# A change to a kernel

A Trainium2 kernel in raw Bass. Each change is traced through the code before it is run; then its result is given, and at the end why.

## The inputs

From the reference program:

~~~python
kernel_name = 'mk_flamingo_gated_d4_seqx_r8_1e69f1'
~~~

The reference program's inputs, by name, type and shape:

~~~text
x: float32 [16, 128, 128]
ctx_1024: float32 [16, 128, 128]
mask_BxS2_if1: int32 [16, 128]
mask_BxSxS2_if1: int32 [16, 128, 128]
mask_BxS2_bk1: bool [16, 128]
g_xattn: float32 [4]
g_ffn: float32 [4]
L0_xattn_Wq: float32 [128, 128]
L0_xattn_bq: float32 [128]
L0_xattn_Wk: float32 [128, 128]
L0_xattn_bk: float32 [128]
L0_xattn_Wv: float32 [128, 128]
L0_xattn_bv: float32 [128]
L0_xattn_Wo: float32 [128, 128]
L0_xattn_bo: float32 [128]
L0_ffn_gate_w: float32 [128, 8]
L0_ffn_bias: float32 [8]
L0_ffn_up_w: float32 [8, 128, 512]
L0_ffn_up_b: float32 [8, 512]
L0_ffn_down_w: float32 [8, 512, 128]
L0_ffn_down_b: float32 [8, 128]
L0_ffn_sw_up: float32 [128, 512]
L0_ffn_sb_up: float32 [512]
L0_ffn_sw_down: float32 [512, 128]
L0_ffn_sb_down: float32 [128]
L1_xattn_Wq: float32 [128, 128]
L1_xattn_bq: float32 [128]
L1_xattn_Wk: float32 [128, 128]
L1_xattn_bk: float32 [128]
L1_xattn_Wv: float32 [128, 128]
L1_xattn_bv: float32 [128]
L1_xattn_Wo: float32 [128, 128]
L1_xattn_bo: float32 [128]
L1_ffn_ln_gamma: float32 [128]
L1_ffn_ln_beta: float32 [128]
L1_ffn_fc1_q: int32 [128, 512]
L1_ffn_fc1_scales: float32 [1, 512]
L1_ffn_fc1_bias: float32 [512]
L1_ffn_fc2_q: int32 [512, 128]
L1_ffn_fc2_scales: float32 [4, 128]
L1_ffn_fc2_bias: float32 [128]
L2_xattn_Wq: float32 [128, 128]
L2_xattn_Wk: float32 [128, 128]
L2_xattn_Wv: float32 [128, 128]
L2_xattn_Wo: float32 [128, 128]
L2_ffn_w_gate: float32 [384, 128]
L2_ffn_w_up: float32 [384, 128]
L2_ffn_w_down: float32 [128, 384]
L3_xattn_Wq: float32 [128, 128]
L3_xattn_Wk: float32 [128, 128]
L3_xattn_Wv: float32 [128, 128]
L3_xattn_Wo: float32 [128, 128]
L3_ffn_rhs: float32 [128, 128]
~~~

## The kernel

This version passes the check below. Parts that the changes do not touch are left out, as marked.

~~~python
from contextlib import ExitStack
import numpy as np
import concourse.bass as bass
from concourse import mybir
F32 = mybir.dt.float32
F16 = mybir.dt.float16
I32 = mybir.dt.int32
U8 = mybir.dt.uint8
ACT = mybir.ActivationFunctionType
ALU = mybir.AluOpType
AX = mybir.AxisListType
ABSMAX = bass.bass_isa.ReduceOp.absmax
P = 128
NB = 16
NL = 4
NH = 16
DK = 8
NC = 4
CT = 512
BC = NB // NC
NG = 4
NE = 9
NI = 4
BIG = 32768.0
MASK_ROW, MAX_ROW = 3, 7
ROUND = 12582912.0
EPS = 1e-5
R_GATES, R_GBIAS, R_PRIO, R_BV, R_BO = 0, 8, 16, 24, 536
R_B2, R_S2, R_N = 1048, 1176, 1688
# ... lines 30 to 39 stand in the diff
    return UNITS * L, NB * L, NC * L
class SelfOrder:
    def __init__(self, engine, sem):
        self.engine, self.sem, self.n, self.base = engine, sem, 0, 0
    def __call__(self, ins):
        self.n += 1
        ins.then_inc(self.sem, 1)
        self.engine.wait_ge(self.sem, self.base + self.n)
# ... lines 48 to 53 left out
def flamingo(nc, a, out):
    with ExitStack() as ctx:
        def sb(name, shape, dt=F32):
            return ctx.enter_context(nc.sbuf_tensor(name, shape, dt))
        def sem(name):
            return ctx.enter_context(nc.semaphore(name))
        def sems(name, n=NL):
            return [sem(f"{name}{i}") for i in range(n)]
        bank = [ctx.enter_context(nc.psum_tensor(f"bank{i}", [P, CT], F32)) for i in range(8)]
        X = sb("X", [P, NB, P])
        XN = sb("XN", [P, NB, P])
        XT = sb("XT", [P, 2, NB, P], F16)
        XTH, XTL = XT[:, 0], XT[:, 1]
        XT32 = XT[:].rearrange("p s b t -> p (s b t)").bitcast(F32)
        CTH = sb("CTH", [P, NB, P], F16)
        CTL = sb("CTL", [P, NB, P], F16)
# ... lines 70 to 76 stand in the diff
        COLS = sb("COLS", [P, C_N])
        DB = sb("DB", [NE, P])
# ... lines 79 to 85 stand in the diff
        ID = sb("ID", [P, P])
        IDH = sb("IDH", [P, P], F16)
        IDB = sb("IDB", [P, P], F16)
        MV = sb("MV", [P, NB, 2])
        ST6 = sb("ST6", [P, NB, 6])
        RSTD = sb("RSTD", [P, NB])
# ... lines 92 to 97 stand in the diff
        AMR = sb("AMR", [P, A_N])
        SC = sb("SC", [P, A_N])
        DS = sb("DS", [P, A_N])
        SMALL = sb("SMALL", [P, 320])
        GWH = sb("GWH", [P, 8], F16)
        GWL = sb("GWL", [P, 8], F16)
# ... lines 104 to 107 left out
        DK_ = sb("DK_", [P, 8])
        HS = sb("HS", [P, 2, NE])
        EXPERTS = sb("EXPERTS", [P, NE, NI + 1])
        EXPERT = sb("EXPERT", [P, 2, NI + 1])
        TG = sb("TG", [P, 8])
# ... lines 113 to 115 left out
        MKH = sb("MKH", [NB, 2, P], F16)
# ... lines 117 to 120 left out
        def region(at, n, dt=F32):
            v = REGION[:, at:at + n]
            return v if dt == F32 else v.bitcast(dt)
        UPH = region(0, 2304, F16).rearrange("p (e i) -> p e i", e=NE)
        UPL = region(2304, 2304, F16).rearrange("p (e i) -> p e i", e=NE)
        DNH = region(4608, 2304, F16).rearrange("p (e i) -> p e i", e=NE)
        DNL = region(6912, 2304, F16).rearrange("p (e i) -> p e i", e=NE)
        G = region(9216, 4096).rearrange("p (s i t) -> p s i t", s=2, i=NI)
        GH = region(13312, 2048, F16).rearrange("p (s i t) -> p s i t", s=2, i=NI)
        GL = region(15360, 2048, F16).rearrange("p (s i t) -> p s i t", s=2, i=NI)
        ACC = region(17408, 2048).rearrange("p (b h) -> p b h", b=NB)
        W9T = region(9216, 1024)
        UPRAW = region(9216, 4608).rearrange("p (e i) -> p e i", e=NE)
        DNRAW = region(13824, 4608).rearrange("p (e i) -> p e i", e=NE)
# ... lines 135 to 142 stand in the diff
        RQ = region(128, 128)
        RQH = region(256, 64, F16)
        RQT = region(320, 64, F16)
        RSG = region(384, 128)
# ... lines 147 to 153 stand in the diff
        qscr = nc.dram_tensor("qscr", (NC, P, NG * CT), F16, kind="Internal").ap()
        mscr = nc.dram_tensor("mscr", (2, NC, CT), F16, kind="Internal").ap()
        ld_w, ld_ctx, ld_x, ld_small, ld_wo, ld_moe, ld_l2 = (
            sem(n) for n in ("ld_w", "ld_ctx", "ld_x", "ld_small", "ld_wo", "ld_moe", "ld_l2"))
        ld_mask, ld_fc, ld_rhs = sem("ld_mask"), sem("ld_fc"), sem("ld_rhs")
        scr_init, mask_put, mask_rows = sem("scr_init"), sem("mask_put"), sem("mask_rows")
        ident = sem("ident")
        am_local, am_all, scales = sem("am_local"), sem("am_all"), sem("scales")
        tanh_done = sem("tanh_done")
        ctx_hi, ctx_lo, w_hi, w_lo = sem("ctx_hi"), sem("ctx_lo"), sem("w_hi"), sem("w_lo")
        moe_hi, moe_lo = sem("moe_hi"), sem("moe_lo")
        mask_ready = sem("mask_ready")
        l2_deq, l2_tr, l2_cp = sem("l2_deq"), sem("l2_tr"), sem("l2_cp")
        kp_mm, kp_sum, kp_lo = sem("kp_mm"), sem("kp_sum"), sem("kp_lo")
        kp_put = sems("kp_put", 2)
        v_mm, v_out, v_ones = sem("v_mm"), sem("v_out"), sem("v_ones")
        xn_ready, xt_mm, xt_hi, xt_lo = (sems(n, 9) for n in ("xn_ready", "xt_mm", "xt_hi", "xt_lo"))
        q_mm, q_sum, q_lo, q_put = sem("q_mm"), sem("q_sum"), sem("q_lo"), sem("q_put")
        stack_in, max_in = sems("stack_in", 4), sems("max_in", 2)
# ... lines 173 to 179 stand in the diff
            sem(n) for n in ("gl_mm", "sig_done", "w9_ready", "w9t_mm", "w9t_cp", "bias_mm", "acc_init"))
        lg_ready, gh_done, l2_norm = sem("lg_ready"), sem("gh_done"), sem("l2_norm")
        up_mm, gelu_done, split_done, dn_mm, comb_done = (
            sem(n) for n in ("up_mm", "gelu_done", "split_done", "dn_mm", "comb_done"))
        moe_done = sem("moe_done")
        fc_ready, h_sum, f1_mm, silu_done, f2_mm, f2_out = (
            sem(n) for n in ("fc_ready", "h_sum", "f1_mm", "silu_done", "f2_mm", "f2_out"))
        gm_part, gm_all = sem("gm_part"), sem("gm_all")
        gu_mm, gu_cp, gq_done, gate_r, sig2, o_q, d_mm, d_out = (
            sem(n) for n in ("gu_mm", "gu_cp", "gq_done", "gate_r", "sig2", "o_q", "d_mm", "d_out"))
        r_q, r_mm, r_cp, z_mm, z_out, stored = (
            sem(n) for n in ("r_q", "r_mm", "r_cp", "z_mm", "z_out", "stored"))
        expert_cp = sem("expert_cp")
        dve_self, pool_self = sem("dve_self"), sem("pool_self")
        block = ctx.enter_context(nc.Block())
        @block.sync
        def _(sp):
            sp.dma_start(WRAW, a["watt"]).then_inc(ld_w, 16)
            sp.dma_start(CRAW, a["ctx_t"]).then_inc(ld_ctx, 16)
# ... lines 199 to 201 left out
            sp.dma_start(X[:], a["x"]).then_inc(ld_x, 16)
# ... lines 203 to 206 left out
            sp.dma_start(WO[:], a["wo"]).then_inc(ld_wo, 16)
            def put_parts(scr, chunk, slot, parts, done):
                dst = scr[chunk].rearrange("(m r) (g t) -> r m g t", r=4, g=NG)
                for row, part in enumerate(parts):
                    sp.dma_start(dst[row], part[:, slot, :]).then_inc(done, 16)
# ... lines 212 to 218 left out
            for L in range(NL):
                units0, batches0, chunks0 = earlier(L)
# ... lines 221 to 229 left out
                def load(c, i):
                    cols = slice(P * i, P * (i + 1))
                    for side, src in enumerate((kscr[L * NC + c], qscr[c])):
                        sp.dma_start(STK[:, side, i, :].rearrange("p (g t) -> p g t", g=NG),
                                     src.rearrange("p (g t) -> p g t", g=NG)[:, :, cols]
                                     ).then_inc(stack_in[i], 16)
                def put_max(b, i):
                    sp.wait_ge(nm_lo, batches0 + b + 1)
                    for part in range(2):
                        dst = STK[MAX_ROW + 4 * part:P:32, 1, i % 4, :].rearrange("p (g t) -> p g t", g=NG)
                        sp.dma_start(dst, NHL[:, i % 2, part, :]).then_inc(max_in[i % 2], 16)
# ... lines 241 to 243 left out
                with sp.Fori(0, NC - 1) as c:
                    for i in range(BC):
                        put_max(4 * c + (i + 1), i + 1)
                        sp.wait_ge(st_done, units0 + 16 * c + 4 * (i + 1))
# ... lines 248 to 256 left out
        def _(pool):
            order = SelfOrder(pool, pool_self)
            for scr, name, n in ((qscr, "q_const", 4 * NC), (kscr, "k_const", 4 * NL * NC)):
                dst = scr.rearrange("c (j i r) t -> r (c j) i t", j=4, r=4)[3]
                pool.dma_start(dst, a[name].rearrange("(o r) t -> o r t", o=1).to_broadcast((n, DK, NG * CT))
# ... lines 262 to 264 left out
            order(pool.memset(ID[:], 0.0))
            order(pool.affine_select(out=ID[:], in_=ID[:], compare_op=ALU.not_equal, fill=1.0, base=0,
                                     pattern=[[-1, P]], channel_multiplier=1))
            pool.tensor_copy(IDH[:], ID[:]).then_inc(ident, 1)
            pool.tensor_scalar(IDB[:], ID[:], BIG, 1.0, ALU.mult, ALU.mult).then_inc(ident, 1)
# ... lines 270 to 275 stand in the diff
            pool.wait_ge(mask_ready, 2)
            pool.wait_ge(scr_init, 32)
            pool.dma_start(mscr.rearrange("i c (b t) -> (c b) i t", b=BC), MKH[:]).then_inc(mask_put, 16)
            pool.wait_ge(mask_put, 16)
            for i, L in enumerate((1, 3)):
                for c in range(NC):
                    dst = kscr[L * NC + c].rearrange("(j r) (g t) -> r j g t", r=32, g=NG)[MASK_ROW]
                    src = mscr[i:i + 1, c:c + 1, :].to_broadcast((4, NG, CT))
                    pool.dma_start(dst, src).then_inc(mask_rows, 16)
            def residual_bias(L):
                pool.wait_ge(xn_ready[2 * L], NB)
                gbo = SMALL[:, 192:320]
                order(pool.tensor_scalar(gbo, ROWS[:, R_BO + P * L:R_BO + P * (L + 1)], TG[:, L:L + 1], 1.0,
                                         ALU.mult, ALU.mult))
                pool.tensor_tensor(X[:], X[:], gbo.rearrange("p (o d) -> p o d", o=1).to_broadcast((P, NB, P)),
# ... lines 291 to 295 left out
            pool.dma_start(FC2I, a["fc2_q"]).then_inc(ld_fc, 16)
            pool.dma_start(MRAW, a["mask2"]).then_inc(ld_fc, 16)
            residual_bias(1)
            pool.wait_ge(ld_fc, 48)
            pool.tensor_scalar(FC1[:], FC1I, -128.0, None, ALU.add).then_inc(fc_ready, 1)
# ... lines 301 to 307 stand in the diff
                pool.partition_all_reduce(SCAL[:, 8 + i:9 + i], SCAL[:, i:i + 1], P, ABSMAX).then_inc(gm_all, 1)
        @block.tensor
        def _(pe):
            def product3(dst, wh, wl, xh, xl, start=True, stop=True):
                pe.matmul(dst, wh, xh, start=start, stop=False)
                pe.matmul(dst, wh, xl, start=False, stop=False)
                return pe.matmul(dst, wl, xh, start=False, stop=stop)
            def norm_transposes(i, src, stage=6):
                for c in range(NC):
# ... lines 317 to 319 left out
                    for b in range(BC):
                        mm = pe.transpose(bank[stage + c % 2][:, P * b:P * (b + 1)], src[:, BC * c + b, :], ID[:])
                    mm.then_inc(xt_mm[i], 1)
            pe.wait_ge(ident, 2)
            pe.wait_ge(l2_deq, 1)
            for m in range(9):
                if m >= 8:
                    pe.wait_ge(l2_cp, 1)
                mm = pe.transpose(bank[6 + m // 4 % 2][:, P * (m % 4):P * (m % 4 + 1)],
                                  L2Q[:, P * m:P * (m + 1)], ID[:])
                if m % 4 == 3 or m == 8:
                    mm.then_inc(l2_tr, 1)
            pe.wait_ge(w_lo, 9)
            pe.wait_ge(ctx_lo, NC)
            def keys(c):
                for L in range(NL):
                    if live(0, 4 * c + (L - 2), 99):
# ... lines 337 to 340 left out
            with pe.Fori(1, NC) as c:
                keys(c)
            def some_values(it):
                for u in range(2):
                    if live(1, it, 99):
                        pe.wait_ge(v_out, 2 * it + (u - 1))
                    b = 2 * it + u
# ... lines 348 to 350 left out
            with pe.Fori(1, NB // 2) as it:
                some_values(it)
            def attention(L):
                units0, batches0, chunks0 = earlier(L)
                norm_transposes(2 * L, XN)
                for c in range(NC):
                    pe.wait_ge(xt_lo[2 * L], c + 1)
                    if c >= 2:
                        pe.wait_ge(q_sum, chunks0 + c - 1)
# ... lines 360 to 371 stand in the diff
                        cols = slice(P * g, P * (g + 1))
                        if L == 2:
                            pe.matmul(dst[:, cols], IDB[:], MB[:, b, :], start=True, stop=False)
# ... lines 375 to 386 stand in the diff
                        cols = slice(P * g, P * (g + 1))
                        if L == 2:
                            pe.matmul(dst[:, cols], MB[:, b, :], IDB[:], start=True, stop=False)
# ... lines 390 to 438 stand in the diff
                pe.wait_ge(xt_lo[1], NC)
                for b in range(NB):
                    mm = product3(bank[0][:, 8 * b:8 * b + 8], XTH[:, b, :], XTL[:, b, :], GWH[:], GWL[:])
                mm.then_inc(gl_mm, 1)
                pe.wait_ge(w9_ready, 1)
                for c in range(NC):
                    if c >= 2:
                        pe.wait_ge(w9t_cp, c - 1)
                    for b in range(BC):
                        mm = pe.transpose(bank[6 + c % 2][0:NE, P * b:P * (b + 1)], W9[:, BC * c + b, :], ID[:])
                    mm.then_inc(w9t_mm, 1)
# ... lines 450 to 452 left out
                    for b in range(BC):
                        mm = pe.matmul(bank[4 + c % 2][:, P * b:P * (b + 1)],
                                       W9T[0:NE, CT * (c % 2) + P * b:CT * (c % 2) + P * (b + 1)], DB[:],
                                       start=True, stop=True)
                    mm.then_inc(bias_mm, 1)
                def up(e, n, c):
                    for i in range(NI):
                        if live(1, n, 99):
# ... lines 461 to 464 left out
                def down(e, n, c):
# ... lines 466 to 470 left out
                    for t in range(BC):
                        tok = slice(P * t, P * (t + 1))
                        for i in range(NI):
                            w = slice(P * i, P * (i + 1))
                            mm = product3(bank[4 + s][:, tok], GH[:, s, i, tok], GL[:, s, i, tok],
                                          DNH[:, e, w], DNL[:, e, w], start=i == 0, stop=i == NI - 1)
                    mm.then_inc(dn_mm, 1)
# ... lines 478 to 504 left out
            def second(c):
# ... lines 506 to 508 left out
                for t in range(BC):
                    for i in range(NI):
                        mm = pe.matmul(bank[4 + c % 2][:, P * t:P * (t + 1)], G[:, c % 2, i, P * t:P * (t + 1)],
                                       FC2[:, i, :], start=i == 0, stop=i == NI - 1)
                mm.then_inc(f2_mm, 1)
            def fixed_point_mlp():
# ... lines 515 to 525 left out
                for b in range(NB):
                    if b >= 2:
                        pe.wait_ge(d_out, b - 1)
                    for i in range(3):
                        mm = pe.matmul(bank[4 + b % 2][:, 0:P], GT[:, i, P * b:P * (b + 1)], WL2T[:, 6 + i, :],
                                       start=i == 0, stop=i == 2)
                    mm.then_inc(d_mm, 1)
            def int8_product():
                pe.wait_ge(r_q, 1)
                pe.transpose(bank[0][:].bitcast(F16)[:, 0:P], RQH, IDH[:]).then_inc(r_mm, 1)
                pe.matmul(bank[1][:, 0:P], SCAL[:, 20:21].to_broadcast((P, P)), ID[:], start=True, stop=True
                          ).then_inc(r_mm, 1)
                for c in range(NC):
# ... lines 539 to 541 left out
                    for b in range(BC):
                        mm = pe.transpose(bank[6 + c % 2][:].bitcast(F16)[:, P * b:P * (b + 1)], XQH[:, BC * c + b, :], IDH[:])
                    mm.then_inc(xt_mm[7], 1)
# ... lines 545 to 559 left out
        def _(act):
            act.wait_ge(scales, 1)
            for c in range(NC):
                act.activation(CTH[:, BC * c:BC * (c + 1), :].rearrange("p b t -> p (b t)"), CRAW[:, CT * c:CT * (c + 1)],
                               ACT.Identity, scale=SC[:, A_CTX:A_CTX + 1]).then_inc(ctx_hi, 1)
            for m in range(9):
                mats = slice(m, m + 1) if m < 8 else slice(8, 12)
                act.activation(WAH[:, mats, :], WRAW[:, mats, :], ACT.Identity, scale=SC[:, m:m + 1]).then_inc(w_hi, 1)
            act.wait_ge(ld_small, 48)
            act.activation(TG[:], ROWS[:, R_GATES:R_GATES + 8], ACT.Tanh).then_inc(tanh_done, 1)
            for i in range(3):
# ... lines 571 to 573 left out
                act.copy(WL2T[:, m:m + n, :].rearrange("p m o -> p (m o)"), bank[6 + i % 2][:, 0:P * n]).then_inc(l2_cp, 1)
            def key_sums(c):
                for L in range(NL):
                    act.wait_ge(kp_mm, 4 * c + (L + 1))
                    if live(0, 4 * c + (L - 2), 99):
                        act.wait_ge(kp_lo, 4 * c + (L - 1))
                    act.activation(PJ[:, L % 2, :], bank[L % 2][:], ACT.Identity, bias=COLS[:, C_BK + L:C_BK + L + 1],
                                   scale=DK_[:, L:L + 1]).then_inc(kp_sum, 1)
            key_sums(0)
            with act.Fori(1, NC) as c:
                key_sums(c)
            act.wait_ge(scales, 2)
            act.activation(GWH[:], COLS[:, C_GW:C_GW + 8], ACT.Identity, scale=SC[:, A_GW:A_GW + 1]).then_inc(moe_hi, 1)
            for e in range(NE):
                act.activation(UPH[:, e, :], UPRAW[:, e, :], ACT.Identity, scale=SC[:, A_UP + e:A_UP + e + 1]
                               ).then_inc(moe_hi, 1)
                act.activation(DNH[:, e, :], DNRAW[:, e, :], ACT.Identity, scale=SC[:, A_DN + e:A_DN + e + 1]
                               ).then_inc(moe_hi, 1)
            def norm_hi(i):
                for c in range(NC):
                    act.wait_ge(xt_mm[i], c + 1)
                    act.copy(XTH[:, BC * c:BC * (c + 1), :].rearrange("p b t -> p (b t)"), bank[6 + c % 2][:]
                             ).then_inc(xt_hi[i], 1)
            def attention(L):
                units0, batches0, chunks0 = earlier(L)
                norm_hi(2 * L)
                for c in range(NC):
                    act.wait_ge(q_mm, chunks0 + c + 1)
                    if c >= 2:
# ... lines 603 to 638 stand in the diff
                act.activation(SIG[:], LG[:], ACT.Sigmoid).then_inc(sig_done, 1)
                for c in range(NC):
                    act.wait_ge(w9t_mm, c + 1)
                    if c >= 2:
                        act.wait_ge(bias_mm, c - 1)
                    act.copy(W9T[0:NE, CT * (c % 2):CT * (c % 2 + 1)], bank[6 + c % 2][0:NE, :]).then_inc(w9t_cp, 1)
                def turn(e, n0, slot):
                    act.copy(EXPERT[:, slot, :], EXPERTS[:, e, :]).then_inc(expert_cp, 1)
                    act.wait_ge(expert_cp, e + 1)
                    for c in range(NC):
                        n = n0 + c
                        for i in range(NI):
                            act.wait_ge(up_mm, n * 4 + (i + 1))
                            if live(2, n, 99):
                                act.wait_ge(split_done, n * 4 + (i - 7))
                            act.activation(G[:, c % 2, i, :], bank[i][:], ACT.Gelu, bias=EXPERT[:, slot, i:i + 1],
                                           scale=EXPERT[:, slot, NI:NI + 1]).then_inc(gelu_done, 1)
                turn(0, 0, 0)
                with act.Fori(0, NE // 2) as pair:
                    for slot in (1, 0):
                        e = 2 * pair + (2 - slot)
                        turn(e, e * 4, slot)
            def quantised_mlp():
                for c in range(NC):
# ... lines 663 to 665 left out
                    act.activation(H32[:, c % 2, :], bank[6 + c % 2][:], ACT.Identity, bias=COLS[:, C_BETA:C_BETA + 1],
                                   scale=COLS[:, C_GAMMA:C_GAMMA + 1]).then_inc(h_sum, 1)
                for c in range(NC):
                    for i in range(NI):
# ... lines 670 to 672 left out
                        act.activation(G[:, c % 2, i, :], bank[i][:], ACT.Silu, bias=COLS[:, C_B1 + i:C_B1 + i + 1],
                                       scale=COLS[:, C_S1 + i:C_S1 + i + 1]).then_inc(silu_done, 1)
            def fixed_point_mlp():
                for c in range(NC):
                    act.wait_ge(xt_mm[5], c + 1)
                    act.copy(XT32[:, CT * c:CT * (c + 1)], bank[6 + c % 2][:]).then_inc(xt_lo[5], 1)
                for m in range(6):
                    dst = GT if m < 3 else UT
                    for c in range(NC):
                        n = 4 * m + c
                        act.wait_ge(gu_mm, n + 1)
                        act.copy(dst[:, m % 3, CT * c:CT * (c + 1)], bank[n % 4][:]).then_inc(gu_cp, 1)
# ... lines 685 to 687 left out
            def int8_product():
                act.wait_ge(r_mm, 1)
                act.copy(RQT, bank[0][:].bitcast(F16)[:, 0:P]).then_inc(r_cp, 1)
# ... lines 691 to 703 left out
        def _(dve):
# ... lines 705 to 712 left out
            def low(dst, src, scale, hi):
                return dve.scalar_tensor_tensor(out=dst, in0=src, scalar=scale, in1=hi, op0=ALU.mult, op1=ALU.subtract)
# ... lines 715 to 720 left out
            dve.tensor_reduce(AM[:, A_CTX:A_CTX + 1], CRAW, AX.X, ALU.max, apply_absolute_value=True).then_inc(am_local, 1)
# ... lines 722 to 729 left out
            for m in range(9):
                mats = slice(m, m + 1) if m < 8 else slice(8, 12)
                dve.wait_ge(w_hi, m + 1)
                low(flat(WAL[:, mats, :]), flat(WRAW[:, mats, :]), SC[:, m:m + 1], flat(WAH[:, mats, :])).then_inc(w_lo, 1)
            dve.wait_ge(ld_mask, 32)
            dve.tensor_scalar(MKH[:, 0, :], MKI[:], 0.0, -BIG, ALU.is_equal, ALU.mult).then_inc(mask_ready, 1)
            dve.tensor_scalar(MKH[:, 1, :], MK8, 0.0, -BIG, ALU.is_equal, ALU.mult).then_inc(mask_ready, 1)
# ... lines 737 to 765 left out
            with dve.Fori(0, NB // 2) as it:
                for u in range(2):
                    dve.wait_ge(v_mm, 2 * it + (u + 1))
# ... lines 769 to 791 left out
            low(GWL[:], COLS[:, C_GW:C_GW + 8], SC[:, A_GW:A_GW + 1], GWH[:]).then_inc(moe_lo, 1)
            for e in range(NE):
                dve.wait_ge(moe_hi, 2 * e + 3)
                low(UPL[:, e, :], UPRAW[:, e, :], SC[:, A_UP + e:A_UP + e + 1], UPH[:, e, :]).then_inc(moe_lo, 1)
                low(DNL[:, e, :], DNRAW[:, e, :], SC[:, A_DN + e:A_DN + e + 1], DNH[:, e, :]).then_inc(moe_lo, 1)
            def stats(src, mv, batches):
# ... lines 798 to 800 left out
                for b in batches:
                    ins = dve.bn_aggr(mv[:, b, :], ST6[:, b, :])
                return ins
            def inverse_root(mv):
# ... lines 805 to 807 left out
                order(dve.tensor_scalar(y.bitcast(I32), y.bitcast(I32), -1.0, float(0x5F3759DF), ALU.mult, ALU.add))
# ... lines 809 to 812 left out
            def normalise(dst, src, mv, ready):
                for b in range(NB):
                    dve.tensor_scalar(dst[:, b, :], src[:, b, :], mv[:, b, 0:1], RSTD[:, b:b + 1],
# ... lines 816 to 819 left out
                    dve.tensor_tensor(flat(XTL[:, BC * c:BC * (c + 1), :]), bank[6 + c % 2][:],
                                      flat(XTH[:, BC * c:BC * (c + 1), :]), ALU.subtract).then_inc(xt_lo[i], 1)
            def attention(L):
                units0, batches0, chunks0 = earlier(L)
                inverse_root(MV)
# ... lines 825 to 831 stand in the diff
                norm_lo(2 * L)
                for c in range(NC):
                    s = c % 2
                    dve.wait_ge(q_sum, chunks0 + c + 1)
                    if c >= 2:
                        dve.wait_ge(q_put, 48 * chunks0 + 48 * (c - 1))
                    order(dve.tensor_copy(PJH[:, s, :], PJ[:, s, :]))
# ... lines 839 to 894 stand in the diff
                normalise(XN, X, MV, xn_ready[1])
                norm_lo(1)
                def each(ap, n=8):
                    return ap.rearrange("p (b o) -> p b o", o=1).to_broadcast((P, NB, n))
# ... lines 899 to 901 left out
                prio = ROWS[:, R_PRIO:R_PRIO + 8].rearrange("p (o e) -> p o e", o=1).to_broadcast((P, NB, 8))
                bias = ROWS[:, R_GBIAS:R_GBIAS + 8].rearrange("p (o e) -> p o e", o=1).to_broadcast((P, NB, 8))
# ... lines 904 to 910 left out
                for _ in range(2):
                    order(dve.tensor_reduce(m, lg, AX.X, ALU.max))
                    order(dve.tensor_tensor(key, lg, each(m), ALU.is_equal))
                    order(dve.tensor_tensor(key, key, prio, ALU.mult))
                    order(dve.tensor_reduce(m, key, AX.X, ALU.max))
                    order(dve.tensor_tensor(key, key, each(m), ALU.is_equal))
# ... lines 917 to 1010 left out
            def fixed_point_mlp():
                part = [0]
                def global_max(pieces):
# ... lines 1014 to 1016 left out
                    dve.tensor_reduce(SCAL[:, i:i + 1], SCAL[:, 16:16 + len(pieces)], AX.X, ALU.max).then_inc(gm_part, 1)
# ... lines 1018 to 1035 left out
                dve.tensor_reduce(SCAL[:, 1:2], SCAL[:, 16:19], AX.X, ALU.max).then_inc(gm_part, 1)
# ... lines 1037 to 1043 left out
                dve.tensor_reduce(SCAL[:, 2:3], SCAL[:, 16:19], AX.X, ALU.max).then_inc(gm_part, 1)
# ... lines 1045 to 1073 left out
            def int8_product():
# ... lines 1075 to 1094 left out
                dve.tensor_scalar(RSG, bank[1][:, 0:P], TG[:, 7:8], None, ALU.mult).then_inc(r_cp, 1)
                dve.wait_ge(r_cp, 2)
                for b in range(NB):
# ... lines 1098 to 1100 left out
                    dve.tensor_tensor(X[:, b, :], X[:, b, :], ON[:, b % 2, :], ALU.add).then_inc(z_out, 1)
            for put in kp_put:
                dve.wait_ge(put, 48 * NC * 2)
            dve.wait_ge(ld_x, 16)
# ... lines 1105 to 1114 left out
def _laid_out(x):
# ... lines 1116 to 1119 left out
    def w(L, name):
        v = np.asarray(x[f"L{L}_xattn_W{name}"])
        return v.T if t[L] else v
    def b(L, name):
        return np.asarray(x[f"L{L}_xattn_b{name}"]) if L < 2 else np.zeros(P, f)
    def row(*parts):
        return np.concatenate([np.asarray(p).reshape(-1) for p in parts]).reshape(1, -1)
    qk = [w(L, n)[:, perm] for n in "qk" for L in range(NL)]
    v = [w(L, "v") for L in range(NL)]
    up = np.concatenate([x["L0_ffn_up_w"], x["L0_ffn_sw_up"][None]])
    dn = np.concatenate([x["L0_ffn_down_w"], x["L0_ffn_sw_down"][None]])
    ub = np.concatenate([x["L0_ffn_up_b"], x["L0_ffn_sb_up"][None]])
    cols = ([b(L, "q")[perm] for L in range(NL)] + [b(L, "k")[perm] for L in range(NL)]
            + list(ub.reshape(NE * NI, P)) + list(x["L1_ffn_fc1_scales"].reshape(NI, P))
            + list(x["L1_ffn_fc1_bias"].reshape(NI, P)) + [x["L1_ffn_ln_gamma"], x["L1_ffn_ln_beta"]]
            + list(np.asarray(x["L0_ffn_gate_w"]).T))
    const = {side: np.zeros((DK, NG * CT), np.float16) for side in "qk"}
    const["q"][0] = BIG
    const["k"][1:3] = BIG
    return {
        "watt": np.stack(qk + v, 1),
        "ctx_t": x["ctx_1024"].transpose(2, 0, 1).reshape(P, NB * P),
        "x": x["x"].transpose(1, 0, 2),
        "cols": np.stack(cols, 1),
        "rows": row(x["g_xattn"], x["g_ffn"], x["L0_ffn_bias"], np.arange(8, 0, -1, dtype=f),
                    *[b(L, "v") for L in range(NL)], *[b(L, "o") for L in range(NL)],
                    x["L1_ffn_fc2_bias"], x["L1_ffn_fc2_scales"]),
        "down_b": np.concatenate([x["L0_ffn_down_b"], x["L0_ffn_sb_down"][None]]),
        "up_w": up.transpose(1, 0, 2),
# ... lines 1149 to 1155 stand in the diff
        "mask1": x["mask_BxS2_if1"],
        "mask2": x["mask_BxSxS2_if1"].transpose(1, 0, 2),
        "mask3": np.asarray(x["mask_BxS2_bk1"]).view(np.int32),
        "q_const": const["q"],
        "k_const": const["k"],
    }
def kernel(**inputs):
# ... lines 1163 to 1165 left out
    arrays = {k: np.ascontiguousarray(v) for k, v in _laid_out({k: np.asarray(v) for k, v in inputs.items()}).items()}
# ... lines 1167 to 1172 left out
~~~

## The check

Each version is built for the chip and then run in the instruction-level simulator with its race detector on. The run must end, and the outputs must be finite and agree with the reference within bounds. A version can fail by a data race, a semaphore race, a deadlock, NaN or inf, wrong values, a read of memory that it has not written, or a refusal by the build. The simulator fills memory that was never written with NaN and refuses most reads of bytes that still belong to an earlier tile.

## Change 1, to the kernel above

~~~diff
--- before.py
+++ after.py
@@ -30,10 +30,14 @@
 C_BQ, C_BK, C_UB, C_S1, C_B1, C_GAMMA, C_BETA, C_GW, C_N = 0, 4, 8, 44, 48, 52, 53, 54, 62
 A_Q, A_K, A_V, A_CTX, A_UP, A_DN, A_GW, A_UB, A_N = 0, 4, 8, 9, 10, 19, 28, 29, 38
 UNITS = NB * 4
+VA_N = NB * NL * NH * (DK + 1)
 ST_LAG, PV_LAG = 9, 10
 NT_LAG, L_LAG = 5, 6
-REC_LAG, ON_LAG, OT_LAG, Y_LAG, STAT_LAG = 13, 14, 16, 18, 19
+OC_LAG, T_LAG, REC_LAG, ON_LAG, OT_LAG, Y_LAG, STAT_LAG = 13, 15, 15, 16, 18, 19, 20
 STEPS = 4 * (NB - 1) + STAT_LAG + 1
+def due(n, lag):
+    b, off = divmod(n - lag, 4)
+    return b if off == 0 and 0 <= b < NB else None
 def live(lo, v, hi):
     return lo <= v < hi if isinstance(v, int) else True
 def earlier(L):
@@ -70,7 +74,8 @@
         WAH = sb("WAH", [P, 12, P], F16)
         WAL = sb("WAL", [P, 12, P], F16)
         WO = sb("WO", [P, NL, P])
-        VA = sb("VA", [P, NB, NL * NH, DK + 1])
+        VAF = sb("VAF", [P, VA_N + 32])
+        VA = VAF[:, 0:VA_N].rearrange("p (b h d) -> p b h d", b=NB, h=NL * NH)
         STK = sb("STK", [P, 2, 4, CT], F16)
         PR = sb("PR", [P, 4, CT])
         ROWS = sb("ROWS", [P, R_N])
@@ -79,7 +84,6 @@
         PJ = sb("PJ", [P, 2, CT])
         PJH = sb("PJH", [P, 2, CT], F16)
         PJL = sb("PJL", [P, 2, CT], F16)
-        MB = sb("MB", [P, NB, P], F16)
         FC1 = sb("FC1", [P, CT], F16)
         FC2 = sb("FC2", [P, NI, P])
         WL2T = sb("WL2T", [P, 9, P])
@@ -92,6 +96,7 @@
         NM = sb("NM", [P, 2, NH])
         NHL = sb("NHL", [NH, 2, 2, P], F16)
         REC = sb("REC", [P, 2, NH])
+        OC = sb("OC", [P, 2, CT])
         ON = sb("ON", [P, 2, P])
         OT = sb("OT", [P, 2, P])
         AM = sb("AM", [P, A_N])
@@ -135,8 +140,9 @@
         FC1I = region(0, 512, I32)
         FC2I = region(512, 512, I32)
         MRAW = region(1024, 2048, I32).rearrange("p (b k) -> p b k", b=NB)
-        XN2 = region(17408, 2048).rearrange("p (b h) -> p b h", b=NB)
+        XN2 = region(4096, 2048).rearrange("p (b h) -> p b h", b=NB)
         H32 = region(3072, 1024).rearrange("p (s t) -> p s t", s=2)
+        MB = region(18432, 1024, F16).rearrange("p (b k) -> p b k", b=NB)
         GT = region(0, 6144).rearrange("p (o t) -> p o t", o=3)
         UT = region(6144, 6144).rearrange("p (o t) -> p o t", o=3)
         TT = region(12288, 6144).rearrange("p (o t) -> p o t", o=3)
@@ -147,7 +153,7 @@
         XQH = region(1024, 1024, F16).rearrange("p (b h) -> p b h", b=NB)
         XQT = region(2048, 1024, F16).rearrange("p (b h) -> p b h", b=NB)
         WRAW = PR[:].rearrange("p s t -> p (s t)")[:, 0:12 * P].rearrange("p (m o) -> p m o", m=12)
-        CRAW = VA[:].rearrange("p b h d -> p (b h d)")[:, 0:NB * P]
+        CRAW = VAF[:, 0:NB * P]
         L2RAW = STK[:].rearrange("p a s t -> p (a s t)").bitcast(F32)[:, 0:9 * P]
         L2Q = PR[:].rearrange("p s t -> p (s t)")[:, 0:9 * P]
         kscr = nc.dram_tensor("kscr", (NL * NC, P, NG * CT), F16, kind="Internal").ap()
@@ -173,7 +179,8 @@
         s_done, max_done, nt_done, nm_hi, nm_lo = (
             sem(n) for n in ("s_done", "max_done", "nt_done", "nm_hi", "nm_lo"))
         st_done, exp_done, pv_done = sem("st_done"), sem("exp_done"), sem("pv_done")
-        rec_done, on_done, ot_done, ot_cp = (sem(n) for n in ("rec_done", "on_done", "ot_done", "ot_cp"))
+        oc_cp, t_mm, rec_done, on_done, ot_done, ot_cp = (
+            sem(n) for n in ("oc_cp", "t_mm", "rec_done", "on_done", "ot_done", "ot_cp"))
         y_done, x_done, xb_done, st6_done, mv_done = (
             sem(n) for n in ("y_done", "x_done", "xb_done", "st6_done", "mv_done"))
         gl_mm, sig_done, w9_ready, w9t_mm, w9t_cp, bias_mm, acc_init = (
@@ -270,6 +277,7 @@
             pool.wait_ge(am_local, 1)
             pool.partition_all_reduce(AMR[:, 0:A_UP], AM[:, 0:A_UP], P, ABSMAX).then_inc(am_all, 1)
             pool.wait_ge(ctx_lo, NC)
+            order(pool.memset(VAF[:, VA_N:], 0.0))
             pool.memset(VA[:, :, :, DK:DK + 1], 1.0).then_inc(v_ones, 1)
             pool.wait_ge(am_local, 2)
             pool.partition_all_reduce(AMR[:, A_UP:], AM[:, A_UP:], P, ABSMAX).then_inc(am_all, 1)
@@ -301,7 +309,7 @@
             order(pool.tensor_scalar(FC2[:].rearrange("p i o -> p (i o)"), FC2I, -128.0, None, ALU.add))
             order(pool.tensor_tensor(FC2[:].rearrange("p i o -> p (i o)"), FC2[:].rearrange("p i o -> p (i o)"),
                                      ROWS[:, R_S2:R_S2 + CT], ALU.mult))
-            order(pool.tensor_scalar(MB[:], MRAW, 0.0, -BIG, ALU.is_equal, ALU.mult))
+            order(pool.tensor_scalar(MB, MRAW, 0.0, -BIG, ALU.is_equal, ALU.mult))
             pool.memset(SCAL[:, 31:32], 0.0).then_inc(fc_ready, 1)
             for i in range(5):
                 pool.wait_ge(gm_part, i + 1)
@@ -360,12 +368,13 @@
                     product3(bank[4 + c % 2][:], WAH[:, L, :], WAL[:, L, :],
                              XTH[:, BC * c:BC * (c + 1), :], XTL[:, BC * c:BC * (c + 1), :]).then_inc(q_mm, 1)
                 pe.wait_ge(q_sum, chunks0 + NC)
-                def scores(n, k, b):
-                    j, slot = k % 4, k // 4 % 4
-                    dst = bank[k % 2]
+                def scores(n):
+                    b, j = divmod(n, 4)
+                    slot = b % 4
+                    dst = bank[n % 2]
                     if j == 0:
-                        pe.wait_ge(stack_in[slot], 8 * batches0 + (b - slot) * 8 + 32)
-                    if live(2, n, UNITS):
+                        pe.wait_ge(stack_in[slot], 8 * batches0 + 32 * (b // 4 + 1))
+                    if n >= 2:
                         pe.wait_ge(max_done, units0 + n - 1)
                     rows = slice(32 * j, 32 * (j + 1))
                     for g in range(NG):
@@ -375,12 +384,13 @@
                         mm = pe.matmul(dst[:, cols], STK[rows, 1, slot, cols], STK[rows, 0, slot, cols],
                                        start=L != 2, stop=True)
                     mm.then_inc(s_done, 1)
-                def shifted(n, k, b):
-                    j, slot = k % 4, k // 4 % 4
-                    dst = bank[2 + k % 2]
+                def shifted(n):
+                    b, j = divmod(n, 4)
+                    slot = b % 4
+                    dst = bank[2 + n % 2]
                     if j == 0:
-                        pe.wait_ge(max_in[slot % 2], 16 * batches0 + (b - slot % 2) * 16 + 32)
-                    if live(2, n, UNITS):
+                        pe.wait_ge(max_in[b % 2], 16 * batches0 + 32 * (b // 2 + 1))
+                    if n >= 2:
                         pe.wait_ge(exp_done, units0 + n - 1)
                     rows = slice(32 * j, 32 * (j + 1))
                     for g in range(NG):
@@ -390,49 +400,49 @@
                         mm = pe.matmul(dst[:, cols], STK[rows, 0, slot, cols], STK[rows, 1, slot, cols],
                                        start=L != 2, stop=True)
                     mm.then_inc(st_done, 1)
-                def values(n, k, b):
-                    j = k % 4
-                    o = bank[4 + k // 4 % 2]
+                def values(n):
+                    b, j = divmod(n, 4)
                     pe.wait_ge(exp_done, units0 + n + 1)
-                    if j == 0 and live(2, b, NB):
-                        pe.wait_ge(on_done, batches0 + b - 1)
+                    if j == 0 and b >= 2:
+                        pe.wait_ge(oc_cp, batches0 + b - 1)
                     for g in range(NG):
-                        h = NG * g + j
-                        mm = pe.matmul(o[:, (DK + 1) * h:(DK + 1) * (h + 1)], PR[:, j, P * g:P * (g + 1)],
-                                       VA[:, b, L * NH + h, :], start=True, stop=True)
+                        at = ((b * NL + L) * NH + NG * g + j) * (DK + 1)
+                        mm = pe.matmul(bank[4 + b % 2][32 * g:32 * (g + 1), P * j:P * (j + 1)],
+                                       VAF[:, at:at + 32], PR[:, j, P * g:P * (g + 1)], start=True, stop=True)
                     mm.then_inc(pv_done, 1)
-                def step(k, n0, b0):
-                    n = n0 + k
-                    if live(0, n, UNITS):
-                        scores(n, k, b0 + k // 4)
-                    b = b0 + (k - NT_LAG) // 4
-                    if (k - NT_LAG) % 4 == 0 and live(0, b, NB):
+                for n in range(STEPS):
+                    b = due(n, OT_LAG)
+                    if b is not None:
+                        pe.wait_ge(on_done, batches0 + b + 1)
+                        pe.wait_ge(nm_lo, batches0 + min(b + 4, NB))
+                        if b >= 1:
+                            pe.wait_ge(x_done, batches0 + b)
+                        pe.transpose(bank[7][:, P:2 * P], ON[:, b % 2, :], ID[:]).then_inc(ot_done, 1)
+                    if n < UNITS:
+                        scores(n)
+                    if 0 <= n - ST_LAG < UNITS:
+                        shifted(n - ST_LAG)
+                    if 0 <= n - PV_LAG < UNITS:
+                        values(n - PV_LAG)
+                    b = due(n, T_LAG)
+                    if b is not None:
+                        pe.wait_ge(oc_cp, batches0 + b + 1)
+                        if b >= 1:
+                            pe.wait_ge(on_done, batches0 + b)
+                        for j in range(4):
+                            mm = pe.transpose(bank[6][:, P * j:P * (j + 1)], OC[:, b % 2, P * j:P * (j + 1)], ID[:])
+                        mm.then_inc(t_mm, 1)
+                    b = due(n, NT_LAG)
+                    if b is not None:
                         pe.wait_ge(max_done, units0 + b * 4 + 4)
-                        if live(1, b, NB):
-                            pe.wait_ge(nm_lo, batches0 + b)
-                        pe.transpose(bank[6][0:NH, 0:P], NM[:, (k - NT_LAG) // 4 % 2, :], ID[:]).then_inc(nt_done, 1)
-                    if live(0, n - ST_LAG, UNITS):
-                        shifted(n - ST_LAG, k - ST_LAG, b0 + (k - ST_LAG) // 4)
-                    if live(0, n - PV_LAG, UNITS):
-                        values(n - PV_LAG, k - PV_LAG, b0 + (k - PV_LAG) // 4)
-                    b = b0 + (k - OT_LAG) // 4
-                    if (k - OT_LAG) % 4 == 0 and live(0, b, NB):
-                        pe.wait_ge(on_done, batches0 + b + 1)
-                        if live(1, b, NB):
-                            pe.wait_ge(x_done, batches0 + b)
-                        pe.transpose(bank[7][:, 0:P], ON[:, (k - OT_LAG) // 4 % 2, :], ID[:]).then_inc(ot_done, 1)
-                    b = b0 + (k - Y_LAG) // 4
-                    if (k - Y_LAG) % 4 == 0 and live(0, b, NB):
+                        if b >= 4:
+                            pe.wait_ge(x_done, batches0 + b - 3)
+                        pe.transpose(bank[7][0:NH, 0:P], NM[:, b % 2, :], ID[:]).then_inc(nt_done, 1)
+                    b = due(n, Y_LAG)
+                    if b is not None:
                         pe.wait_ge(ot_cp, batches0 + b + 1)
-                        pe.matmul(bank[7][:, 0:P], OT[:, (k - Y_LAG) // 4 % 2, :], WO[:, L, :], start=True, stop=True
+                        pe.matmul(bank[7][:, 2 * P:3 * P], OT[:, b % 2, :], WO[:, L, :], start=True, stop=True
                                   ).then_inc(y_done, 1)
-                for n in range(32):
-                    step(n % 16, n - n % 16, (n - n % 16) // 4)
-                with pe.Fori(2, 4) as it:
-                    for k in range(16):
-                        step(k, it * 16, it * 4)
-                for n in range(16 * 4, STEPS):
-                    step(n % 16, n - n % 16, (n - n % 16) // 4)
             def experts():
                 norm_transposes(1, XN)
                 pe.wait_ge(moe_lo, 2 * NE + 1)
@@ -603,36 +613,33 @@
                         act.wait_ge(q_lo, chunks0 + c - 1)
                     act.activation(PJ[:, c % 2, :], bank[4 + c % 2][:], ACT.Identity, bias=COLS[:, C_BQ + L:C_BQ + L + 1],
                                    scale=DS[:, A_Q + L:A_Q + L + 1]).then_inc(q_sum, 1)
-                def step(k, n0, b0):
-                    n = n0 + k
-                    b = b0 + (k - L_LAG) // 4
-                    if (k - L_LAG) % 4 == 0 and live(0, b, NB):
-                        i = (k - L_LAG) // 4 % 2
+                for n in range(STEPS):
+                    b = due(n, OT_LAG)
+                    if b is not None:
+                        act.wait_ge(ot_done, batches0 + b + 1)
+                        if b >= 2:
+                            act.wait_ge(y_done, batches0 + b - 1)
+                        act.copy(OT[:, b % 2, :], bank[7][:, P:2 * P]).then_inc(ot_cp, 1)
+                    b = due(n, L_LAG)
+                    if b is not None:
                         act.wait_ge(nt_done, batches0 + b + 1)
-                        if live(2, b, NB):
-                            act.wait_ge(max_in[i], 16 * batches0 + (b - i) * 16)
-                        act.activation(NHL[:, i, 0, :], bank[6][0:NH, 0:P], ACT.Copy, scale=1.0 / BIG
+                        if b >= 2:
+                            act.wait_ge(max_in[b % 2], 16 * batches0 + 32 * (b // 2))
+                        act.activation(NHL[:, b % 2, 0, :], bank[7][0:NH, 0:P], ACT.Copy, scale=1.0 / BIG
                                        ).then_inc(nm_hi, 1)
                     m = n - ST_LAG
-                    if live(0, m, UNITS):
+                    if 0 <= m < UNITS:
                         act.wait_ge(st_done, units0 + m + 1)
-                        if live(4, m, UNITS):
+                        if m >= 4:
                             act.wait_ge(pv_done, units0 + m - 3)
-                        act.activation(PR[:, (k - ST_LAG) % 4, :], bank[2 + (k - ST_LAG) % 2][:], ACT.Exp,
-                                       scale=float(DK) ** -0.5).then_inc(exp_done, 1)
-                    b = b0 + (k - OT_LAG) // 4
-                    if (k - OT_LAG) % 4 == 0 and live(0, b, NB):
-                        act.wait_ge(ot_done, batches0 + b + 1)
-                        if live(2, b, NB):
-                            act.wait_ge(y_done, batches0 + b - 1)
-                        act.copy(OT[:, (k - OT_LAG) // 4 % 2, :], bank[7][:, 0:P]).then_inc(ot_cp, 1)
-                for n in range(32):
-                    step(n % 16, n - n % 16, (n - n % 16) // 4)
-                with act.Fori(2, 4) as it:
-                    for k in range(16):
-                        step(k, it * 16, it * 4)
-                for n in range(16 * 4, STEPS):
-                    step(n % 16, n - n % 16, (n - n % 16) // 4)
+                        act.activation(PR[:, m % 4, :], bank[2 + m % 2][:], ACT.Exp, scale=float(DK) ** -0.5
+                                       ).then_inc(exp_done, 1)
+                    b = due(n, OC_LAG)
+                    if b is not None:
+                        act.wait_ge(pv_done, units0 + b * 4 + 4)
+                        if b >= 2:
+                            act.wait_ge(t_mm, batches0 + b - 1)
+                        act.copy(OC[:, b % 2, :], bank[4 + b % 2][:]).then_inc(oc_cp, 1)
             def experts():
                 norm_hi(1)
                 act.wait_ge(lg_ready, 1)
@@ -825,7 +832,7 @@
                 if L == 2:
                     dve.wait_ge(fc_ready, 2)
                     keep = SMALL[:, 64:64 + NB]
-                    order(dve.tensor_reduce(keep, MB[:], AX.X, ALU.max))
+                    order(dve.tensor_reduce(keep, MB, AX.X, ALU.max))
                     order(dve.tensor_scalar(keep, keep, 0.0, None, ALU.is_equal))
                     order(dve.tensor_tensor(RSTD[:], RSTD[:], keep, ALU.mult))
                 normalise(XN, X, MV, xn_ready[2 * L])
@@ -839,56 +846,44 @@
                     dve.tensor_tensor(PJL[:, s, :], PJ[:, s, :], PJH[:, s, :], ALU.subtract).then_inc(q_lo, 1)
                 if L < 2:
                     dve.wait_ge(xb_done, L + 1)
-                def step(k, n0, b0):
-                    n = n0 + k
-                    b = b0 + (k - L_LAG) // 4
-                    if (k - L_LAG) % 4 == 0 and live(0, b, NB):
-                        i = (k - L_LAG) // 4 % 2
+                heads = bank[6][:].rearrange("p (h d) -> p h d", d=32)
+                for n in range(STEPS):
+                    b = due(n, L_LAG)
+                    if b is not None:
                         dve.wait_ge(nm_hi, batches0 + b + 1)
-                        low(NHL[:, i, 1, :], bank[6][0:NH, 0:P], 1.0 / BIG, NHL[:, i, 0, :]).then_inc(nm_lo, 1)
-                    b = b0 + (k - STAT_LAG) // 4
-                    if (k - STAT_LAG) % 4 == 0 and live(0, b, NB):
+                        low(NHL[:, b % 2, 1, :], bank[7][0:NH, 0:P], 1.0 / BIG, NHL[:, b % 2, 0, :]).then_inc(nm_lo, 1)
+                    b = due(n, STAT_LAG)
+                    if b is not None:
                         dve.wait_ge(x_done, batches0 + b + 1)
-                        dve.wait_ge(ld_x, 16)
                         dve.bn_stats(ST6[:, b, :], X[:, b, :]).then_inc(st6_done, 1)
-                    if live(0, n, UNITS):
-                        j, par = k % 4, k // 4 % 2
+                    if n < UNITS:
+                        b, j = divmod(n, 4)
                         dve.wait_ge(s_done, units0 + n + 1)
-                        if j == 0 and live(2, b0 + k // 4, NB):
-                            dve.wait_ge(nt_done, batches0 + b0 + (k // 4 - 1))
-                        dve.tensor_reduce(NM[:, par, 4 * j:4 * j + 4], bank[k % 2][:].rearrange("p (g t) -> p g t", g=NG),
+                        if j == 0 and b >= 2:
+                            dve.wait_ge(nt_done, batches0 + b - 1)
+                        dve.tensor_reduce(NM[:, b % 2, 4 * j:4 * j + 4], bank[n % 2][:].rearrange("p (g t) -> p g t", g=NG),
                                           AX.X, ALU.max, negate=True).then_inc(max_done, 1)
-                    b = b0 + (k - REC_LAG) // 4
-                    if (k - REC_LAG) % 4 == 0 and live(0, b, NB):
-                        i = (k - REC_LAG) // 4 % 2
-                        o = bank[4 + i][:, 0:NH * (DK + 1)].rearrange("p (h d) -> p h d", d=DK + 1)
-                        dve.wait_ge(pv_done, units0 + b * 4 + 4)
-                        dve.reciprocal(REC[:, i, :], o[:, :, DK]).then_inc(rec_done, 1)
-                    b = b0 + (k - ON_LAG) // 4
-                    if (k - ON_LAG) % 4 == 0 and live(0, b, NB):
-                        i = (k - ON_LAG) // 4 % 2
-                        o = bank[4 + i][:, 0:NH * (DK + 1)].rearrange("p (h d) -> p h d", d=DK + 1)
+                    b = due(n, STAT_LAG)
+                    if b is not None:
+                        dve.wait_ge(st6_done, batches0 + b + 1)
+                        dve.bn_aggr(MV[:, b, :], ST6[:, b, :]).then_inc(mv_done, 1)
+                    b = due(n, REC_LAG)
+                    if b is not None:
+                        dve.wait_ge(t_mm, batches0 + b + 1)
+                        dve.reciprocal(REC[:, b % 2, :], heads[:, :, DK]).then_inc(rec_done, 1)
+                    b = due(n, ON_LAG)
+                    if b is not None:
                         dve.wait_ge(rec_done, batches0 + b + 1)
-                        if live(2, b, NB):
+                        if b >= 2:
                             dve.wait_ge(ot_done, batches0 + b - 1)
-                        dve.tensor_tensor(ON[:, i, :].rearrange("p (h d) -> p h d", d=DK), o[:, :, 0:DK],
-                                          REC[:, i, :].rearrange("p (h o) -> p h o", o=1).to_broadcast((P, NH, DK)),
+                        dve.tensor_tensor(ON[:, b % 2, :].rearrange("p (h d) -> p h d", d=DK), heads[:, :, 0:DK],
+                                          REC[:, b % 2, :].rearrange("p (h o) -> p h o", o=1).to_broadcast((P, NH, DK)),
                                           ALU.mult).then_inc(on_done, 1)
-                    b = b0 + (k - Y_LAG) // 4
-                    if (k - Y_LAG) % 4 == 0 and live(0, b, NB):
+                    b = due(n, Y_LAG)
+                    if b is not None:
                         dve.wait_ge(y_done, batches0 + b + 1)
-                        dve.scalar_tensor_tensor(out=X[:, b, :], in0=bank[7][:, 0:P], scalar=TG[:, L:L + 1],
+                        dve.scalar_tensor_tensor(out=X[:, b, :], in0=bank[7][:, 2 * P:3 * P], scalar=TG[:, L:L + 1],
                                                  in1=X[:, b, :], op0=ALU.mult, op1=ALU.add).then_inc(x_done, 1)
-                for n in range(32):
-                    step(n % 16, n - n % 16, (n - n % 16) // 4)
-                with dve.Fori(2, 4) as it:
-                    for k in range(16):
-                        step(k, it * 16, it * 4)
-                for n in range(16 * 4, STEPS):
-                    step(n % 16, n - n % 16, (n - n % 16) // 4)
-                    b = n - 16 * 4
-                    dve.wait_ge(st6_done, batches0 + b + 1)
-                    dve.bn_aggr(MV[:, b, :], ST6[:, b, :]).then_inc(mv_done, 1)
                 dve.wait_ge(mv_done, batches0 + NB)
             def experts():
                 inverse_root(MV)
@@ -1149,7 +1144,7 @@
         "down_w": dn.reshape(NE, NI, P, P).transpose(2, 0, 1, 3).reshape(P, NE, CT),
         "w_l2": np.concatenate([np.asarray(x[f"L2_ffn_w_{n}"]).reshape(3, P, P).transpose(1, 0, 2).reshape(P, 3 * P)
                                 for n in ("gate", "up")] + [x["L2_ffn_w_down"]], 1),
-        "wo": np.stack([w(L, "o") for L in range(NL)], 1),
+        "wo": np.stack([w(L, "o").reshape(NG, 4, DK, P).transpose(1, 0, 2, 3).reshape(P, P) for L in range(NL)], 1),
         "rhs_t": x["L3_ffn_rhs"].T,
         "fc1_q": x["L1_ffn_fc1_q"],
         "fc2_q": x["L1_ffn_fc2_q"].reshape(NI, P, P).transpose(1, 0, 2).reshape(P, CT),
~~~

### Trace

1. The diff, in order.
   - Constants: `VA_N`; lags become OC 13, T 15, REC 15, ON 16, OT 18, Y 19, STAT 20; new `due`.
   - `VA` becomes a view of `VAF`, with 32 extra columns.
   - SBUF `MB` is dropped and `OC` is added.
   - `XN2` moves to REGION 4096, and `MB` to REGION 18432.
   - `CRAW` is now a view of `VAF`.
   - Semaphores `oc_cp` and `t_mm` are added.
   - Pool: memset of the `VAF` tail; `MB` written as a view.
   - PE: `scores`, `shifted` and `values` rewritten; `values` swaps its operands and writes quadrants of banks 4/5; four transposes go to bank 6; NT, OT and Y share bank 7; the loop is unrolled.
   - ACT: unrolled; OT copy, L, exp, then the OC copy.
   - DVE: reads `heads` in bank 6, with a new block order.
   - Host: `wo` rows permuted.

2. Space and the new views. `OC` is 2*512*4 = 4096 bytes and the removed `MB` was 16*128*2 = 4096 bytes, so net growth is the 128-byte tail. `MB` takes 1024 fp32 words, which is 2048 fp16 = 16*128, and ends at 19456, where `ACC` ends too. `TT` ends at 18432, so it stays clear of `MB`.

3. Does the moved `XN2` (4096 to 6144) hit live data? It lies over `UPL` and `DNH`, which layer 0's experts use, and over `GT`, which layer 2 writes after `gu_mm`. `H32` ends at 4096 and `MRAW` at 3072. `MB` overlaps `ACC`, but Pool writes `MB` after `residual_bias(1)`, whose `pool.wait_ge(xn_ready[2 * L], NB)` needs DVE to have passed layer 0's experts. The printed regions do not clash.

4. Who writes the bytes that `VAF[:, at:at + 32]` reads? The largest `at` is 9216 - 9 = 9207, ending at 9239, within 9248. The tail comes from `order(pool.memset(VAF[:, VA_N:], 0.0))`, which completes before `v_ones`. The other columns are V and ones of later heads, written before attention. The 23 surplus rows are finite.

5. Is the head order right? `values` puts head 4g+j at partitions 32g.. and columns P*j... The transposes put it at bank 6 columns 128j+32g+d, so `heads` index 4j+g. `ON` column (4j+g)*8+d meets `wo` reshaped as (g, j, d) and transposed to (j, g, d). These agree, and d = 8 is the ones column.

6. Is the PE output legal? It covers 32 partitions starting at 0, 32, 64 or 96. The Trainium skill's TensorE page allows those start partitions as column tiles. Each matmul has start and stop true, so no sum is left open when a later one clears bits in its quadrant.

7. Bank 7 before step 18: NT(0) at step 5, L(0) at 6, NT(1) at 9. The old wait on `nm_lo` at NT is gone. Can NT(1) overwrite while ACT or DVE reads NT(0)? NT(1) waits `max_done` >= 8, which DVE raises at step 7, after its `low` of step 6; that `low` waited `nm_hi` >= 1, so the ACT read is over. The Trainium skill's PSUM page calls the VectorE queue strict FIFO. NT(2) at 13 and NT(3) at 17 close the same way, with `max_done` 12 and 16.

8. Steps 10 to 17 for batch 0. `values(0..3)` run on PE at steps 10 to 13. ACT at 13 waits `pv_done` >= 4 and copies bank 4 to `OC`, raising `oc_cp` to 1. PE at 15 waits `oc_cp` >= 1 and transposes into bank 6; `t_mm` becomes 1. DVE at 15 makes `REC`, and at 16 makes `ON` after `rec_done`; `on_done` becomes 1. PE at 17 does NT(3) and `nt_done` becomes 4. Everything reaches step 18.

9. PE at step 18, L = 0, batches0 = 0: `due(18, 18)` is 0. The first block of the step is
   `pe.wait_ge(on_done, batches0 + b + 1)`: 1, met.
   `pe.wait_ge(nm_lo, batches0 + min(b + 4, NB))`: needs 4.
   Only then comes the transpose that raises `ot_done` to 1. Is `nm_lo` 4 reachable first? It counts DVE's `low` for batches 0 to 3. Batch 3 has L at 4*3 + 6 = 18, the same step.

10. DVE at step 18: its first block is L, with b = 3: `dve.wait_ge(nm_hi, batches0 + b + 1)` needs 4. `nm_hi` is raised only by ACT's `NHL[:, b % 2, 0, :]` activation, so ACT must do batch 3's L.

11. ACT at step 18. The blocks are printed in this order: first `b = due(n, OT_LAG)` giving 0, with `act.wait_ge(ot_done, batches0 + b + 1)`, which needs 1; after it `b = due(n, L_LAG)` giving 3, which would raise `nm_hi` to 4. Earlier ACT steps did L for batches 0, 1 and 2 at steps 6, 10 and 14, so `nm_hi` stands at 3.

12. Can another instruction break the ring? `ot_done` is incremented only by PE's OT transpose, which sits behind the `nm_lo` wait. `nm_lo` is incremented only by DVE's `low`, and `nm_hi` only by ACT. Each engine takes its waits in program order. So PE waits on DVE for `nm_lo` 4, DVE waits on ACT for `nm_hi` 4, and ACT waits on PE for `ot_done` 1. No timing avoids it. In the removed code OT and NT used different banks and OT had no `nm_lo` wait; the ring comes from the new wait together with ACT's new block order.

13. Remaining places, briefly. NT(4) at PE step 21 waits `x_done` >= 1, raised by DVE's Y block at step 19; that order would be sound, but it is never reached. Bank 6 reuse at step 19 waits `on_done` >= 1, which is met. The `wo` change and `MB` matter only later.

14. Weighing. The space, layout and early bank 7 checks close. The ring at step 18 of layer 0's attention is certain on every schedule and comes before any output is stored. No race was found on the way to it. The forecast is that PE, ACT and DVE stop for ever at step 18, with the sync engine then stuck behind them.

Verdict before the run: it deadlocks (chance of passing: 3 in 100).

### Result

The version deadlocked.

~~~text
DeadlockException: Deadlock detected!
simulate(): machine quiescent with 30 timeline(s) still parked — deadlock:
  core 0 I-10255: parked on SemWait { wait: SyncWait { sync_type: semaphore, id: 185, ant_name: Some("nm_hi"), wait_mode: sem_ge_imm, wait_value: Some(4), wait_reg: None }, receive_overhead_ns: 7 }
  core 0 I-1066: parked on SemWait { wait: SyncWait { sync_type: semaphore, id: 186, ant_name: Some("nm_lo"), wait_mode: sem_ge_imm, wait_value: Some(4), wait_reg: None }, receive_overhead_ns: 29 }
[cut]
~~~

## Trying a fix

Steps 9 to 12 found this ring: the message's `nm_hi` wait for 4 is DVE's, its `nm_lo` wait for 4 is PE's; ACT's `ot_done` line is cut. A repair must let ACT run L(3) before OT(0) while keeping the bank 7 guard, so those blocks change places.

~~~diff
--- before.py
+++ after.py
@@ -615,10 +615,4 @@
                                    scale=DS[:, A_Q + L:A_Q + L + 1]).then_inc(q_sum, 1)
                 for n in range(STEPS):
-                    b = due(n, OT_LAG)
-                    if b is not None:
-                        act.wait_ge(ot_done, batches0 + b + 1)
-                        if b >= 2:
-                            act.wait_ge(y_done, batches0 + b - 1)
-                        act.copy(OT[:, b % 2, :], bank[7][:, P:2 * P]).then_inc(ot_cp, 1)
                     b = due(n, L_LAG)
                     if b is not None:
@@ -628,4 +622,10 @@
                         act.activation(NHL[:, b % 2, 0, :], bank[7][0:NH, 0:P], ACT.Copy, scale=1.0 / BIG
                                        ).then_inc(nm_hi, 1)
+                    b = due(n, OT_LAG)
+                    if b is not None:
+                        act.wait_ge(ot_done, batches0 + b + 1)
+                        if b >= 2:
+                            act.wait_ge(y_done, batches0 + b - 1)
+                        act.copy(OT[:, b % 2, :], bank[7][:, P:2 * P]).then_inc(ot_cp, 1)
                     m = n - ST_LAG
                     if 0 <= m < UNITS:
~~~

At step 18 ACT needs only `nt_done` 4 and `max_in[1]` 32, both raised by earlier work, so `nm_hi`, `nm_lo`, `ot_done` and `ot_cp` follow in turn. Later batches repeat this with the counts shifted, up to batch 12; after that no L block falls in the same step. No count or space changes. The open risk is what the deadlock hid: bank 7 sharing without an `nm_lo` wait at NT, the new `OC` and bank 6 path, and `MB` and `XN2` in later layers. Their printed orders close, so a pass is likely. Chance of passing: 85 in 100.

The patched version passed the check.

The run confirms in the simulator, the patched version not having been run on a chip, that the new ACT order ends and computes right values. It cures the ring and gives up only ACT's new block order, in which the OT copy stood ahead of L(b+3). `put_max(3)` in the sync engine also waits for `nm_lo` 4.

## Why change 1 failed

Each engine takes its waits in program order, so a wait must not stand ahead of an instruction on the same engine without which its count cannot be reached. The rule comes from the code's waits. Before the change, ACT's L block came ahead of its OT copy, and PE's OT transpose had no `nm_lo` wait. A chip would hang too: the Trainium skill's page on debugging hangs lists an unsatisfiable set of semaphore waits as a cause.

The trace in hindsight. The forecast was right, and steps 9 to 12 decided it. Step 4's claim that V and ones are written before attention, and step 14's that no output is stored earlier, rest partly on left-out lines. The patched version keeps the space, region, head-order and bank 7 code of steps 2 to 8 and 13, so its pass in the simulator supports their closings there. The waits of step 13 that come after step 18 were not reached in the failing version; in the patched version they are all met.

To carry over. When the blocks of a pipeline step are reordered on an engine or a new wait is added, take the first step where two lags fall together and follow each engine's waits in program order for a ring.
